# A change to a kernel

A Trainium2 kernel in raw Bass. Each change is traced through the code before it is run; then its result is given, and at the end why.

## The inputs

From the reference program:

~~~python
kernel_name = 'mk_seq_postln_d2_jaxref_r8_4fcd9f'
~~~

The reference program's inputs, by name, type and shape:

~~~text
L0_attn_x: float32 [4, 512, 128]
L0_attn_W_qkv: float32 [384, 128]
L0_attn_W_out: float32 [128, 128]
L0_ffn_shared_w1: float32 [512, 128]
L0_ffn_shared_w2: float32 [128, 512]
L0_ffn_experts_w1: float32 [8, 512, 128]
L0_ffn_experts_w2: float32 [8, 128, 512]
L0_ffn_gate_w: float32 [8, 128]
L1_attn_norm_w: float32 [128]
L1_attn_W_in: float32 [128, 512]
L1_attn_conv_w: float32 [256, 1, 4]
L1_attn_W_x: float32 [256, 96]
L1_attn_W_dt: float32 [64, 256]
L1_attn_b_dt: float32 [256]
L1_attn_A_log: float32 [256, 16]
L1_attn_D_param: float32 [256]
L1_attn_W_out: float32 [256, 128]
L1_ffn_w_router: float32 [128, 8]
L1_ffn_w_gate: float32 [8, 128, 512]
L1_ffn_w_up: float32 [8, 128, 512]
L1_ffn_w_down: float32 [8, 512, 128]
L1_ffn_ws_gate: float32 [128, 512]
L1_ffn_ws_up: float32 [128, 512]
L1_ffn_ws_down: float32 [512, 128]
~~~

## The kernel

This version passes the check below. Parts that the changes do not touch are left out, as marked.

~~~python
import numpy as np
import concourse.bass as bass
from concourse import mybir
from contextlib import ExitStack, contextmanager
F32 = mybir.dt.float32
BF16 = mybir.dt.bfloat16
I32 = mybir.dt.int32
U32 = mybir.dt.uint32
ALU = mybir.AluOpType
ACT = mybir.ActivationFunctionType
AXX = mybir.AxisListType.X
ds = bass.ds
P = 128
D = 128
NB = 4
S = 512
QT = S // P
T = NB * S
NT = T // P
NE = 8
HID = 512
HB = HID // P
ROUTED = (2 * T + NE * (P - 1)) // P
# ... lines 24 to 27 left out
EH = EI // P
# ... lines 29 to 35 left out
NEVER = -3.0e38
class Steps:
    def __init__(self, eng, sem):
        self.eng, self.sem, self.n, self.marks = eng, sem, 0, 0
# ... lines 40 to 43 left out
    def link(self, ins):
        self.mark(ins)
        self.eng.wait_ge(self.sem, self.n)
    @contextmanager
    def loop(self, lo, hi, per):
        base, before = self.n, self.marks
# ... lines 50 to 56 left out
        self.sem, self.base = sem, base
    def at(self, n):
        return self.sem, n + self.base
def build(nc, a, out):
    ctx = ExitStack()
    with ctx:
        def sb(name, shape, dt=F32):
            return ctx.enter_context(nc.sbuf_tensor(name, shape, dt))
        def sem(name):
            return ctx.enter_context(nc.semaphore(name))
# ... lines 67 to 72 left out
        before = sb("before", [P, P])
# ... lines 74 to 76 left out
        w1 = sb("w1", [P, (NE + 1) * HID])
        w2 = sb("w2", [P, (NE + 1) * HID])
        wg = sb("wg", [P, (NE + 1) * HID])
        wu = sb("wu", [P, (NE + 1) * HID])
        wd = sb("wd", [P, (NE + 1) * HID])
# ... lines 82 to 95 left out
        nT_all = sb("nT_all", [P, T])
# ... lines 97 to 104 left out
        logits = sb("logits", [P, NT, NE])
        rank8 = sb("rank8", [P, NE]); rank8i = sb("rank8i", [P, NE], I32)
        slot_row = sb("slot_row", [P, ROUTED]); slot_rowi = sb("slot_rowi", [P, ROUTED], I32)
        eq = sb("eq", [P, NT, NE]); sc = sb("sc", [P, NT, NE]); l2 = sb("l2", [P, NT, NE])
# ... lines 109 to 119 stand in the diff
        lane = sb("lane", [P, PAIRS], BF16); slot_of = sb("slot_of", [P, PAIRS], BF16)
        counti = sb("counti", [P, P], I32); count_up = sb("count_up", [P, P], BF16)
# ... lines 122 to 131 left out
        th, ga, hs, hT = ([wide[:, (2 * j + k) * HID:(2 * j + k + 1) * HID] for k in range(2)] for j in range(4))
# ... lines 133 to 151 left out
        sT = [area(6720 + 2048 * k, HB, S) for k in range(2)]
        base = [wide[:, 0:T], area(0, T)]
# ... lines 154 to 162 left out
        dA = [area(8200 + 1024 * k, EH, S) for k in range(2)]
# ... lines 164 to 174 left out
        ps = ctx.enter_context(nc.psum_tensor("ps", [P, 8, 512], F32))
        def bank(k, n=512):
            return ps[:, k, 0:n]
# ... lines 178 to 184 left out
        def x_seq(b):
            return x_all[:, ds(b * QT * D, QT * D)].rearrange("p (q w) -> p q w", w=D)
        def tiles(ap):
            return ap.rearrange("p (q d) -> p q d", d=D)
# ... lines 189 to 204 left out
        normed_set = layers("normed_set", NB); kept = layers("kept", NB)
        xs_stored = layers("xs_stored", 16 * NB)
        nT_ps = layers("nT_ps", NB); nT_set = layers("nT_set", NB)
        logit_ps = layers("logit_ps", NB); logits_set = layers("logits_set", NB)
        mask_set = layers("mask_set", 1); count_ps = layers("count_ps", 1)
        counts_taken = layers("counts_taken", 1)
# ... lines 211 to 213 left out
        sh_ps = layers("sh_ps", NB * HB); gate_set = layers("gate_set", 0); sT_set = layers("sT_set", NB * HB)
        sy_ps = layers("sy_ps", NB); base_set = layers("base_set", NB)
# ... lines 216 to 219 left out
        hs_set = layers("hs_set", ROUTED); hT_ps = layers("hT_ps", ROUTED)
        hT_set = layers("hT_set", ROUTED); y_ps = layers("y_ps", ROUTED)
# ... lines 222 to 231 left out
        a_set = sem("a_set"); xn_set = sem("xn_set")
# ... lines 233 to 252 left out
        before_ps, tiles_ps = (ps[:, 0, P + k * NT * NE:P + (k + 1) * NT * NE] for k in range(2))
# ... lines 254 to 261 left out
        def _(sp):
# ... lines 263 to 300 left out
            def spread_rows(b):
# ... lines 302 to 306 left out
                for j in range(NS):
# ... lines 308 to 312 left out
                    sp.dma_start(bc_all[j % 4], bc_rows[n:n + 1, :].to_broadcast([P, 2 * S])).then_inc(bc_loaded[j % 4], 16)
# ... lines 314 to 316 left out
            with sp.Fori(0, NB) as b:
                sp.wait_ge(*layer_out[1].at(b + 1))
                sp.dma_start(out[ds(b * S, S), :].rearrange("(q p) d -> p q d", p=P),
                             x_seq(b)).then_inc(out_stored, 16)
            sp.wait_ge(out_stored, 16 * NB)
        @block.tensor
        def _(pe):
            mm_ = nc.tensor.matmul
            tr = nc.tensor.transpose
            pe.wait_ge(ld_att, 64)
            mm_(bank(5, P), wq[:, :], wk[:, :], start=True, stop=True).then_inc(w_ps, 1)
            mm_(bank(6, P), wv[:, :], woT[:, :], start=True, stop=True).then_inc(w_ps, 1)
            pe.wait_ge(consts, 4)
            pe.wait_ge(w_set, 2)
            def project(b):
                pe.wait_ge(xb_loaded, b * 16 + 16)
                for q in range(QT):
                    last = tr(ps[:, 6, q * P:(q + 1) * P], xb[:, q, :], ident[:, :])
                last.then_inc(xbT_ps, 1)
                pe.wait_ge(xbT_set, b + 1)
                mm_(bank(5), wqk[:, :], xbT, start=True, stop=True).then_inc(qm_ps, 1)
# ... lines 338 to 354 stand in the diff
                    mm_(bank(q), qmT[:, q * P:(q + 1) * P], xbT, start=True, stop=True).then_inc(scores_ps, 1)
                pe.wait_ge(v_set, b + 1)
                if not final:
# ... lines 358 to 382 left out
            pe.wait_ge(ld_gate, 32)
# ... lines 384 to 444 stand in the diff
                        expert.clear()
                        return pe.value_load(slot_e[0:1, i:i + 1], min_val=0, max_val=NE * HID)
# ... lines 447 to 449 left out
                def step(m, k):
                    i = m * RING + k
                    x, h, t, y = i + 2, i + 1, i, i - 1
                    if valid(x):
# ... lines 454 to 456 left out
                        tr(bank(0, P), xin[q][:, 0:D], ident[:, :]).then_inc(x_ps[l].sem, 1)
                    if valid(h):
# ... lines 459 to 461 left out
                        wait_pos(pe, hs_set[l], h - 1)
# ... lines 463 to 468 left out
                    if valid(t):
                        p = k % 2
                        pe.wait_ge(*hs_set[l].at(t + 1))
                        wait_pos(pe, hT_set[l], t - 1)
# ... lines 473 to 475 left out
                    if valid(y):
                        p = (k - 1) % 2
                        e = expert_of(y, k - 1)
                        pe.wait_ge(*hT_set[l].at(y + 1))
# ... lines 480 to 487 left out
            pe.wait_ge(diag_set, 2 + EH)
# ... lines 489 to 495 stand in the diff
                    pe.wait_ge(delta_set, x)
                for q in range(QT):
                    last = tr(ps[:, LOOSE[0], q * P:(q + 1) * P], xn[:, q, :], ident[:, :])
                last.then_inc(xn_ps, 1)
            def convolve(x, h):
                pe.wait_ge(xnT_set, x + 1)
# ... lines 502 to 507 stand in the diff
                    last = mm_(bank(LOOSE[h]), w_conv[:, k, h * P:(h + 1) * P], xnT[:, k:k + S], start=(k == 0), stop=(k == KC - 1))
# ... lines 509 to 514 left out
            def project_low(x):
# ... lines 516 to 519 left out
                if x >= 2:
                    pe.wait_ge(*nT_set[1].at(x - 1))
# ... lines 522 to 524 left out
            def project_dt(x):
                pe.wait_ge(dts_set, x + 1)
                if x >= 2:
                    pe.wait_ge(*logits_set[1].at(x - 1))
# ... lines 529 to 602 left out
            for k in (2, 1):
# ... lines 604 to 613 stand in the diff
            steps = Steps(act, act_step)
            def cp(dst, src, **kw):
                return A(dst, src, ACT.Copy, **kw)
            act.wait_ge(w_ps, 1)
            cp(wqk[:, :], bank(5, P)).then_inc(w_set, 1)
            act.wait_ge(w_ps, 2)
            cp(wvo[:, :], bank(6, P)).then_inc(w_set, 1)
            def project(b):
                act.wait_ge(xbT_ps, b + 1)
                cp(xbT, bank(6)).then_inc(xbT_set, 1)
            def values(b):
                act.wait_ge(v_ps, b + 1)
                cp(v_all[:, ds(b * S, S)], bank(6)).then_inc(v_set, 1)
            def router(l, b, k=5):
                act.wait_ge(*nT_ps[l].at(b + 1))
                cp(nT_all[:, b * S:(b + 1) * S], bank(k)).then_inc(nT_set[l].sem, 1)
            def attend(b, first, final):
# ... lines 631 to 641 left out
                for q in range(QT):
                    act.wait_ge(pT_ps, b * QT + (q + 1))
                    cp(pT[q % 2], bank(7)).then_inc(pT_set, 1)
# ... lines 645 to 649 left out
            act.dma_start(w1[:], a["w1"]).then_inc(ld_f0, 16)
            for b in range(1, NB - 1):
# ... lines 652 to 670 stand in the diff
                    A(egap[:, :], gap[:, :], ACT.Exp).then_inc(egap_set[l].sem, 1)
                    if l:
                        act.wait_ge(*gap_set[l].at(2))
                        A(sc[:, :, :], l2[:, :, :], ACT.Exp).then_inc(egap_set[l].sem, 1)
                def step(m, k):
                    i = m * RING + k
                    h, t, y = i + 1, i, i - 1
                    if valid(h):
                        p = (k + 1) % 2
                        act.wait_ge(*h_ps[l].at(h + 1))
                        if l:
                            wait_pos(act, hs_set[l], h - 1)
                            A(th[p], bank(4 + p), ACT.Silu).then_inc(th_set[l].sem, 1)
                        else:
                            wait_pos(act, hT_ps[l], h - 1)
                            A(hs[p], bank(4 + p), ACT.Silu).then_inc(hs_set[l].sem, 1)
                    if valid(t):
# ... lines 688 to 690 left out
                        cp(hT[p], bank(2 + p)).then_inc(hT_set[l].sem, 1)
                    if valid(y):
                        q = (k - 1) % 4
# ... lines 694 to 702 stand in the diff
                for t in range(b * QT, b * QT + QT):
                    last = A(x_tile(t), tile_of(base[1], t), ACT.Identity, bias=pull[:, t:t + 1], scale=inv2[:, 0, t:t + 1])
# ... lines 705 to 707 left out
            A(a_neg[:, :], a_log[:, :], ACT.Exp).then_inc(a_set, 1)
            act.wait_ge(taps_ps, 1)
            cp(w_dt[DTR:DTR + 1, :], ps[DTR:DTR + 1, LOOSE[1], 0:EI]).then_inc(bias_set, 1)
# ... lines 711 to 723 left out
            def take_xnT(x):
                act.wait_ge(xn_ps, x + 1)
                A(xnT[:, KC - 1:KC - 1 + S], bank(LOOSE[0]), ACT.Copy, scale=norm_w[:, 0:1]).then_inc(xnT_set, 1)
# ... lines 727 to 803 left out
            act.preload_act_table(ACT.Exp)
            soft_parts(0)
            soft_log(0)
# ... lines 807 to 816 stand in the diff
        def _(dve):
# ... lines 818 to 823 left out
            def take_logits(l, b, k=6):
                dve.wait_ge(*logit_ps[l].at(b + 1))
                V.tensor_copy(logits[:].rearrange("p t e -> p (t e)")[:, ds(b * QT * NE, QT * NE)],
                              ps[:, k, 0:QT * NE]).then_inc(logits_set[l].sem, 1)
# ... lines 828 to 836 left out
            def norm_apply(l, b):
                dve.wait_ge(*rstd_set[l].at(b + 1))
                for q in range(QT):
                    last = V.tensor_scalar(normed[:, q, :], pre[:, q, :], mv[:, q, 0:1], rstd[:, q:q + 1],
                                           ALU.subtract, ALU.mult)
                last.then_inc(normed_set[l].sem, 1)
# ... lines 843 to 849 stand in the diff
                                                  scalar=rinv[:, q:q + 1], in1=x_tile(b * QT + q),
                                                  op0=ALU.mult, op1=ALU.add)
# ... lines 852 to 857 stand in the diff
                for q in range(QT):
                    dve.wait_ge(scores_ps, b * QT + (q + 1))
                    link(V.reduce_max(mx[:, q:q + 1], bank(q), AXX))
                    V.tensor_scalar(nmx[:, q:q + 1], mx[:, q:q + 1], -SCALE, None, ALU.mult).then_inc(nmax_set, 1)
                if not final:
# ... lines 863 to 870 stand in the diff
            link(V.tensor_copy(rank8[:, :], rank8i[:, :]))
            link(V.tensor_copy(slot_row[:, :], slot_rowi[:, :]))
            link(V.memset(carry[:, :, :], 1.0))
# ... lines 874 to 879 left out
            attend(0, True, False)
# ... lines 881 to 894 stand in the diff
                    return ap.unsqueeze(2).to_broadcast(tok_exp)
                def over_t(ap):
# ... lines 897 to 967 stand in the diff
                    link(V.tensor_tensor(held[:, :], held[:, :], vacant[:, :], ALU.add))
                    link(V.tensor_scalar(held_i[:, :], held[:, :], -1.0, 0.0, ALU.add, ALU.max))
                    link(V.tensor_scalar(source[:, :], held_i[:, :], T - 1, None, ALU.bitwise_and))
# ... lines 971 to 977 stand in the diff
                        link(V.reduce_sum(zsum[:, :], sc[:, :, :], AXX))
                        link(V.tensor_scalar(zsum[:, :], zsum[:, :], 1e-8, 1.0, ALU.mult, ALU.add))
                        link(V.tensor_tensor(den[:, :], zsum[:, :], egap[:, :], ALU.add))
                    else:
# ... lines 982 to 989 stand in the diff
                    if valid(x):
# ... lines 991 to 994 left out
                    if l and valid(h):
                        p = (k + 1) % 2
# ... lines 997 to 1041 stand in the diff
                for k in range(2):
                    for q in range(QT):
                        t = b * QT + q
                        steps.mark(V.scalar_tensor_tensor(out=own[q], in0=tile_of(y_k[k], t), scalar=gates[k][:, t:t + 1],
                                                          in1=own[q], op0=ALU.mult, op1=ALU.add))
# ... lines 1047 to 1052 left out
            def variances(l, g):
# ... lines 1054 to 1057 left out
                V.tensor_scalar(spread[:, 0, first * QT:end * QT], v, LN_EPS, None, ALU.add).then_inc(var_set[l].sem, 1)
            def pull_mean(l, g):
                first, end = GROUPS[l][g]
                own = slice(first * QT, end * QT)
# ... lines 1062 to 1064 left out
            def norm_group(l, g):
                first, end = GROUPS[l][g]
                own = slice(first * QT, end * QT)
                if g == 0:
                    pull_mean(l, g)
                else:
                    dve.wait_ge(*std_set[l].at(g + 1))
                    link(V.tensor_tensor(std_inv[:, own], spread[:, 0, own], inv2[:, 0, own], ALU.mult))
                    V.tensor_tensor(rms[:, own], std_inv[:, own], inv2[:, 1, own], ALU.mult).then_inc(rms_set, 1)
                for b in range(first, end):
                    for t in range(b * QT, b * QT + QT):
                        last = V.tensor_scalar(x_tile(t), tile_of(base[l], t), all_mv[:, t, 0:1], inv2[:, 0, t:t + 1],
                                               ALU.subtract, ALU.mult)
                    last.then_inc(layer_out[l].sem, 1)
            moe(0)
# ... lines 1080 to 1087 stand in the diff
                            w_in[:, 0:EI].unsqueeze(1).to_broadcast([P, KC, EI]), ALU.mult).then_inc(taps_set, 1)
            def hand_over(x):
# ... lines 1090 to 1097 left out
                V.scalar_tensor_tensor(out=delta, in0=ps[:, LOOSE[0]:LOOSE[1] + 1:LOOSE[1] - LOOSE[0], :], scalar=0.0, in1=u2,
                                       op0=ALU.max, op1=ALU.add).then_inc(delta_set, 1)
# ... lines 1100 to 1102 left out
            def gate_sum(b):
                dve.wait_ge(y_sum, b * NS + NS)
                dve.wait_ge(zs_set, b * EH + EH)
                V.tensor_tensor(yg, ps[:, 6:8, :], zs[b % 2], ALU.mult).then_inc(yg_set, 1)
            def add_residual(b):
                dve.wait_ge(o_ps, b + 1)
                if b > 0:
                    dve.wait_ge(*normed_set[1].at(b))
                V.scalar_tensor_tensor(out=pre[:, :, :], in0=x_seq(b), scalar=2.0,
                                       in1=tiles(bank(LOOSE[1])), op0=ALU.mult, op1=ALU.add).then_inc(o_added, 1)
                dve.wait_ge(o_added, b + 1)
                norm_stats(lambda ins: ins.then_inc(stats_set[1].sem, 1))
            def state(n, j, between):
# ... lines 1116 to 1125 left out
                V.tensor_tensor_scan(st[j % 2].rearrange("p h t -> p (h t)"),
                                     dA[j % 2].rearrange("p h t -> p (h t)"),
                                     dbu.rearrange("p h t -> p (h t)"), 0.0,
                                     ALU.mult, ALU.add).then_inc(st_set, 1)
            def states(b):
                after, before = b > 0, b < NB - 1
                for j in range(NS):
                    def between():
                        if after and j == 1:
                            gate_sum(b - 1)
                        if after and j == 4:
                            add_residual(b - 1)
                        if after and j == 10:
                            take_logits(1, b - 1, LOOSE[1])
                    state(b * NS + j, j, between)
                if before:
                    hand_over(b + 1)
                    weigh_input(b + 1)
# ... lines 1144 to 1149 stand in the diff
            norm_group(0, 1)
            hand_over(0)
            weigh_input(0)
            for b in range(NB):
# ... lines 1154 to 1160 stand in the diff
        def _(pool):
            G = nc.gpsimd
# ... lines 1163 to 1167 left out
            G.memset(ones[:, :], 1.0).then_inc(consts, 1)
# ... lines 1169 to 1173 left out
            G.memset(eps[:, 1, :], RMS_EPS).then_inc(consts, 1)
            pool.wait_ge(consts, 4)
            G.memset(dts[DTR:DTR + 1, :], 1.0).then_inc(consts, 1)
            pool.wait_ge(consts, 5)
            G.iota(rank8i[:, :], pattern=[[-1, NE]], base=NE, channel_multiplier=0).then_inc(consts, 1)
            G.iota(counti[:, :], pattern=[[1, P]], base=0, channel_multiplier=0).then_inc(consts, 1)
            G.iota(group_i[:, :], pattern=[[1, PAIRS]], base=0, channel_multiplier=0).then_inc(consts, 1)
            G.iota(row_i[:, :], pattern=[[1, 1]], base=1, channel_multiplier=1).then_inc(consts, 1)
            G.iota(slot_rowi[:, :], pattern=[[P, ROUTED]], base=0, channel_multiplier=0).then_inc(consts, 1)
            def diagonals():
                pool.wait_ge(ld_ss, 16 * 10)
                pool.wait_ge(*kept[0].at(NB))
                pool.wait_ge(*nT_set[0].at(NB))
# ... lines 1187 to 1190 left out
                G.tensor_tensor(bias_diag.rearrange("p (h e) -> p h e", h=EH),
                                ident[:, :].unsqueeze(1).to_broadcast([P, EH, P]),
                                b_dt[:, :].unsqueeze(2).to_broadcast([P, EH, P]), ALU.mult).then_inc(diag_set, 1)
# ... lines 1194 to 1196 left out
            def inverse_std(l, b):
# ... lines 1198 to 1202 left out
                else:
                    link(pw)
                    link(G.tensor_tensor(shift[:, :], mv[:, :, 0], rstd[:, :], ALU.mult))
                    G.tensor_scalar(shift[:, :], shift[:, :], -1.0, None, ALU.mult).then_inc(rstd_set[l].sem, 1)
            def inverse_group(l, g):
                first, end = GROUPS[l][g]
                own = slice(first * QT, end * QT)
# ... lines 1210 to 1215 stand in the diff
                    pool.wait_ge(*normed_set[0].at(b + 1))
                    G.tensor_copy(x_seq(b), normed[:, :, :]).then_inc(kept[0].sem, 1)
# ... lines 1218 to 1220 left out
            def lost_part(x):
# ... lines 1222 to 1224 left out
                G.tensor_tensor(u2, u2, u1, ALU.add).then_inc(soft_fix, 1)
            def states(b):
                for j in range(NS):
# ... lines 1228 to 1232 left out
                    G.tensor_tensor(hc[j % 4], st[j % 2],
                                    bc_all[j % 4][:, S:2 * S].unsqueeze(1).to_broadcast([P, EH, S]), ALU.mult).then_inc(hc_set, 1)
# ... lines 1235 to 1242 left out
                    states(b)
                inverse_std(1, NB - 1)
# ... lines 1245 to 1250 stand in the diff
                    if i < ROUTED:
                        if i >= RING:
# ... lines 1253 to 1261 left out
                                             oob_is_err=False).then_inc(ys_sent[l][y % 4].sem, 16)
            norm_attention()
# ... lines 1264 to 1269 stand in the diff
    import concourse.bacc as bacc
    from concourse.bass_utils import run_bass_kernel_spmd
# ... lines 1272 to 1306 left out
~~~

## The check

Each version is built for the chip and then run in the instruction-level simulator with its race detector on. The run must end, and the outputs must be finite and agree with the reference within bounds. A version can fail by a data race, a semaphore race, a deadlock, NaN or inf, wrong values, a read of memory that it has not written, or a refusal by the build. The simulator fills memory that was never written with NaN and refuses most reads of bytes that still belong to an earlier tile.

## Change 1, to the kernel above

~~~diff
--- before.py
+++ after.py
@@ -109,11 +109,11 @@
         oh = [sb(f"oh{k}", [P, NT, NE]) for k in range(2)]
         mm = [sb(f"mm{k}", [P, NT]) for k in range(2)]
         ms = [sb(f"ms{k}", [P, NT]) for k in range(2)]
-        mask = sb("mask", [P, NT, NE])
+        mask = sb("mask", [P, NE, NT])
         gap = sb("gap", [P, NT]); egap = sb("egap", [P, NT]); den = sb("den", [P, NT]); zsum = sb("zsum", [P, NT])
         gates = [sb(f"gates{k}", [P, NT]) for k in range(2)]
         carry = sb("carry", [P, NE, NT])
-        tot = sb("tot", [P, NE, NT]); incl = sb("incl", [P, NE, NT])
+        incl = sb("incl", [P, NE, NT])
         cnt_i = sb("cnt_i", [P, NE], I32); cnt = sb("cnt", [P, NE]); ends = sb("ends", [P, NE]); offs = sb("offs", [P, NE])
         pos = sb("pos", [P, NT, NE]); posk = sb("posk", [P, NT, NE]); posf = sb("posf", [P, 2, NT])
         posi = sb("posi", [P, PAIRS], I32); lane_i = sb("lane_i", [P, PAIRS], I32); slot_i = sb("slot_i", [P, PAIRS], I32)
@@ -338,17 +338,45 @@
                 for q in range(QT):
                     last = mm_(ps[:, 6, q * P:(q + 1) * P], xbT[:, q * P:(q + 1) * P], wvo[:, :], start=True, stop=True)
                 last.then_inc(v_ps, 1)
-            def router(l, b):
+            def turn_rows(l, b):
                 pe.wait_ge(*normed_set[l].at(b + 1))
                 for q in range(QT):
                     last = tr(ps[:, 5, q * P:(q + 1) * P], normed[:, q, :], ident[:, :])
                 last.then_inc(nT_ps[l].sem, 1)
+            def score_rows(l, b):
                 pe.wait_ge(*nT_set[l].at(b + 1))
                 for q in range(QT):
                     last = mm_(ps[:, 6, q * NE:(q + 1) * NE], nT_all[:, b * S + q * P:b * S + (q + 1) * P], gate[l][:, :],
                                start=True, stop=True)
                 last.then_inc(logit_ps[l].sem, 1)
                 pe.wait_ge(*logits_set[l].at(b + 1))
+            def router(l, b):
+                turn_rows(l, b)
+                score_rows(l, b)
+            def shared_up(l, b, blocks=range(HB)):
+                pe.wait_ge(*nT_set[l].at(b + 1))
+                for j in blocks:
+                    n = b * HB + j
+                    own = slice(NE * HID + j * P, NE * HID + (j + 1) * P)
+                    if l == 0:
+                        if b > 1:
+                            pe.wait_ge(*sT_set[0].at(n - HB + 1))
+                        mm_(bank(4 + j if b else j), w1[:, own], nT_all[:, b * S:(b + 1) * S], start=True, stop=True).then_inc(sh_ps[0].sem, 1)
+                    else:
+                        if n >= 2:
+                            pe.wait_ge(*gate_set[1].at(n - 1))
+                        mm_(bank(4 + j % 2), wg[:, own], nT_all[:, b * S:(b + 1) * S], start=True, stop=True)
+                        mm_(bank(6 + j % 2), wu[:, own], nT_all[:, b * S:(b + 1) * S], start=True, stop=True)\
+                            .then_inc(sh_ps[1].sem, 1)
+            def shared_down(l, b):
+                pe.wait_ge(*sT_set[l].at((b + 1) * HB))
+                if b >= 2:
+                    pe.wait_ge(*base_set[l].at(b - 1))
+                for q in range(QT):
+                    for j in range(HB):
+                        last = mm_(ps[:, 2 + b % 2, q * P:(q + 1) * P], sT[b % 2][:, j, q * P:(q + 1) * P],
+                                   (wd if l else w2)[:, NE * HID + j * D:NE * HID + (j + 1) * D], start=(j == 0), stop=(j == HB - 1))
+                last.then_inc(sy_ps[l].sem, 1)
             def attend(b, first, final):
                 pe.wait_ge(qmT_set, b + 1)
                 for q in range(QT):
@@ -384,61 +412,51 @@
             for b in range(1, NB - 1):
                 attend(b, False, False)
             attend(NB - 1, False, True)
-            router(0, NB - 1)
-            def shared_up(l, b, blocks=range(HB)):
-                pe.wait_ge(*nT_set[l].at(b + 1))
-                for j in blocks:
-                    n = b * HB + j
-                    own = slice(NE * HID + j * P, NE * HID + (j + 1) * P)
-                    if l == 0:
-                        if b > 0:
-                            pe.wait_ge(*sT_set[0].at(n - HB + 1))
-                        mm_(bank(4 + j), w1[:, own], nT_all[:, b * S:(b + 1) * S], start=True, stop=True).then_inc(sh_ps[0].sem, 1)
-                    else:
-                        if n >= 2:
-                            pe.wait_ge(*sT_set[1].at(n - 1))
-                        mm_(bank(4 + j % 2), wg[:, own], nT_all[:, b * S:(b + 1) * S], start=True, stop=True)
-                        mm_(bank(6 + j % 2), wu[:, own], nT_all[:, b * S:(b + 1) * S], start=True, stop=True)\
-                            .then_inc(sh_ps[1].sem, 1)
+            pe.wait_ge(ld_f0, 32)
+            shared_up(0, 0, (0, 1, 2))
+            turn_rows(0, NB - 1)
+            shared_up(0, 0, (3,))
+            score_rows(0, NB - 1)
             def moe(l):
                 wa, wb, wc = ((w1, None, w2), (wg, wu, wd))[l]
                 hbank = (4, 6)
                 pe.wait_ge(*((ld_f0, 32), (ld_f1, 48))[l])
                 def counts():
                     pe.wait_ge(*mask_set[l].at(1))
-                    flat = mask[:, :, :].rearrange("p t e -> p (t e)")
+                    if l == 0:
+                        pe.wait_ge(*sT_set[0].at(HB))
+                    flat = mask[:, :, :].rearrange("p e t -> p (e t)")
                     mm_(before_ps, before[:, :], flat, start=True, stop=True)
                     mm_(tiles_ps, ones[:, :], flat, start=True, stop=True).then_inc(count_ps[l].sem, 1)
-                    pe.wait_ge(*counts_taken[l].at(1))
                 def table():
                     pe.wait_ge(*onehot_set[l].at(1))
                     for g in range(PAIRS):
                         last = mm_(ps[:, 1, 0:2 * ROUTED], lane_oh[:, g, :], marks[:, g, :, :].rearrange("p c s -> p (c s)"),
                                    start=(g == 0), stop=(g == PAIRS - 1))
                     last.then_inc(table_ps[l].sem, 1)
-                def shared_down(b):
-                    pe.wait_ge(*sT_set[l].at((b + 1) * HB))
-                    if b >= 2:
-                        pe.wait_ge(*base_set[l].at(b - 1))
-                    for q in range(QT):
-                        for j in range(HB):
-                            last = mm_(ps[:, 2 + b % 2, q * P:(q + 1) * P], sT[b % 2][:, j, q * P:(q + 1) * P],
-                                       wc[:, NE * HID + j * D:NE * HID + (j + 1) * D], start=(j == 0), stop=(j == HB - 1))
-                    last.then_inc(sy_ps[l].sem, 1)
                 if l == 0:
-                    shared_up(0, 0)
-                shared_up(l, 1, (0, 1))
+                    shared_up(l, 1, (0, 1, 2))
+                else:
+                    shared_up(l, 0, (3,))
                 counts()
-                shared_up(l, 1, (2, 3))
-                shared_down(0)
-                shared_up(l, 2)
-                shared_down(1)
-                shared_up(l, 3)
-                table()
-                shared_down(2)
-                shared_down(3)
+                shared_up(l, 1, (3,) if l == 0 else range(HB))
+                shared_down(l, 0)
+                if l == 0:
+                    shared_up(l, 2)
+                    shared_down(l, 1)
+                    table()
+                    shared_up(l, 3)
+                else:
+                    shared_up(l, 2, (0, 1))
+                    table()
+                    shared_down(l, 1)
                 pe.wait_ge(*expert_set[l].at(1))
-                pe.wait_ge(*base_set[l].at(NB))
+                pe.wait_ge(*counts_taken[l].at(1))
+                pe.wait_ge(*base_set[l].at(2))
+                if l:
+                    pe.wait_ge(*gate_set[1].at(2 * HB + 2))
+                else:
+                    pe.wait_ge(*sT_set[0].at(NB * HB))
                 expert = {}
                 def expert_of(i, k):
                     if isinstance(i, int):
@@ -489,7 +507,10 @@
             for k in range(2):
                 mm_(bank(6 + k), ones[:, :], tap_diag[:, k * 512:(k + 1) * 512], start=True, stop=True)
             mm_(ps[0:DTR + 1, LOOSE[1], 0:EI], ones[:, 0:DTR + 1], bias_diag, start=True, stop=True).then_inc(taps_ps, 1)
-            pe.wait_ge(a_set, 2)
+            pe.wait_ge(*hT_set[0].at(ROUTED))
+            shared_down(0, 2)
+            pe.wait_ge(bias_set, 1)
+            shared_down(0, 3)
             def turn_xn(x):
                 pe.wait_ge(xn_set, x + 1)
                 if x > 0:
@@ -502,6 +523,8 @@
                 if x == 0 and h == 0:
                     pe.wait_ge(taps_set, 1)
                     pe.wait_ge(bias_set, 1)
+                if x == 0 and h == 1:
+                    pe.wait_ge(*base_set[0].at(NB))
                 if h == 1 and x >= 2:
                     pe.wait_ge(o_added, x - 1)
                 for k in range(KC):
@@ -604,10 +627,14 @@
                 add_up(NB * NS - k, NS - k)
             project_out(NB - 1)
             pe.wait_ge(ld_f1, 48)
-            shared_up(1, 0)
+            shared_up(1, 0, (0, 1, 2))
             turn_normed(NB - 1)
             route_out(NB - 1)
             moe(1)
+            shared_up(1, 2, (2, 3))
+            shared_down(1, 2)
+            shared_up(1, 3)
+            shared_down(1, 3)
         @block.scalar
         def _(act):
             A = nc.scalar.activation
@@ -652,19 +679,23 @@
                 attend(b, False, False)
             act.dma_start(w2[:], a["w2"]).then_inc(ld_f0, 16)
             attend(NB - 1, False, True)
-            router(0, NB - 1)
-            def shared_silu(l, b):
-                for j in range(HB):
+            def shared_silu(l, b, blocks=range(HB)):
+                for j in blocks:
                     n = b * HB + j
                     act.wait_ge(*sh_ps[l].at(n + 1))
                     if l == 0:
                         if b >= 2:
                             act.wait_ge(*sy_ps[0].at(b - 1))
-                        A(sT[b % 2][:, j, :], bank(4 + j), ACT.Silu).then_inc(sT_set[0].sem, 1)
+                        A(sT[b % 2][:, j, :], bank(4 + j if b else j), ACT.Silu).then_inc(sT_set[0].sem, 1)
                     else:
                         if n >= 2:
                             act.wait_ge(*sT_set[1].at(n - 1))
-                        A(th[j % 2], bank(4 + j % 2), ACT.Silu).then_inc(gate_set[1].sem, 1)
+                        A(th[j % 2], bank(4 + j % 2), ACT.Silu)
+                        cp(ga[j % 2], bank(6 + j % 2)).then_inc(gate_set[1].sem, 1)
+            act.preload_act_table(ACT.Silu)
+            shared_silu(0, 0, (0, 1, 2))
+            router(0, NB - 1)
+            shared_silu(0, 0, (3,))
             def moe(l):
                 def exp_gaps():
                     act.wait_ge(*gap_set[l].at(1))
@@ -694,9 +725,13 @@
                         act.wait_ge(*y_ps[l].at(y + 1))
                         wait_pos(act, ys_sent[l][q], (m * (RING // 4) + (k - 1) // 4) * 16)
                         cp(yout[q][:, :], bank(1, D)).then_inc(yout_set[l].sem, 1)
-                for b in range(l, NB):
-                    shared_silu(l, b)
+                shared_silu(l, 1)
+                shared_silu(l, 2, (0, 1) if l else range(HB))
                 exp_gaps()
+                if l:
+                    act.wait_ge(*sT_set[1].at(2 * HB + 2))
+                else:
+                    shared_silu(l, 3)
                 slot_steps(act.Fori(0, LOOP_TRIPS), step)
             def last_norm(b):
                 act.wait_ge(pull_set, b + 2)
@@ -807,10 +842,14 @@
             for b in range(NB):
                 states(b)
             act.preload_act_table(ACT.Silu)
-            shared_silu(1, 0)
+            shared_silu(1, 0, (0, 1))
             apply_norm(NB - 1)
             router(1, NB - 1, LOOSE[0])
+            shared_silu(1, 0, (2, 3))
             moe(1)
+            act.wait_ge(*hs_set[1].at(ROUTED))
+            shared_silu(1, 2, (2, 3))
+            shared_silu(1, 3)
             for b in range(NB):
                 last_norm(b)
         @block.vector
@@ -843,7 +882,7 @@
             def reuse(l, b):
                 dve.wait_ge(*xs_stored[l].at(b * 16 + 16))
                 dve.wait_ge(*kept[l].at(b + 1))
-            def attend_norm(b):
+            def attend_norm(b, between=lambda: None):
                 dve.wait_ge(ctx_ps, b * QT + QT)
                 for q in range(QT):
                     last = V.scalar_tensor_tensor(out=pre[:, q, :], in0=ps[:, 4, q * P:(q + 1) * P],
@@ -852,6 +891,7 @@
                 last.then_inc(ctx_added, 1)
                 dve.wait_ge(ctx_added, b + 1)
                 norm_stats(lambda ins: ins.then_inc(stats_set[0].sem, 1))
+                between()
                 norm_apply(0, b)
             ATT_NORM = NORM_STEPS
             def attend(b, first, final):
@@ -863,8 +903,9 @@
                     take_qm(b + 1)
                 if not first:
                     attend_norm(b - 1)
-                    take_logits(0, b - 1)
-                    reuse(0, b - 1)
+                    if not final:
+                        take_logits(0, b - 1)
+                        reuse(0, b - 1)
                 dve.wait_ge(probs_set, b * QT + QT)
                 link(V.reciprocal(rinv, rs))
             dve.wait_ge(consts, 10)
@@ -881,14 +922,32 @@
             for b in range(1, NB - 1):
                 attend(b, False, False)
             attend(NB - 1, False, True)
-            attend_norm(NB - 1)
+            def last_but_one():
+                take_logits(0, NB - 2)
+                reuse(0, NB - 2)
+            EARLY = NT - QT
+            def top_two(t0, t1, done=link):
+                n = t1 - t0
+                own = slice(t0, t1)
+                def over_e(ap):
+                    return ap.unsqueeze(2).to_broadcast([P, n, NE])
+                src = logits
+                for k in range(2):
+                    link(V.reduce_max(mm[k][:, own], src[:, own, :], AXX))
+                    link(V.tensor_tensor(eq[:, own, :], src[:, own, :], over_e(mm[k][:, own]), ALU.is_equal))
+                    link(V.tensor_tensor(sc[:, own, :], eq[:, own, :], rank8[:, :].unsqueeze(1).to_broadcast([P, n, NE]), ALU.mult))
+                    link(V.reduce_max(ms[k][:, own], sc[:, own, :], AXX))
+                    link(V.tensor_tensor(oh[k][:, own, :], sc[:, own, :], over_e(ms[k][:, own]), ALU.is_equal))
+                    if k == 0:
+                        link(V.scalar_tensor_tensor(out=l2[:, own, :].rearrange("p t e -> p (t e)"),
+                                                    in0=oh[0][:, own, :].rearrange("p t e -> p (t e)"), scalar=NEVER,
+                                                    in1=logits[:, own, :].rearrange("p t e -> p (t e)"),
+                                                    op0=ALU.mult, op1=ALU.add))
+                        src = l2
+                done(V.tensor_tensor(mask.rearrange("p e t -> p t e")[:, own, :], oh[0][:, own, :], oh[1][:, own, :], ALU.add))
+            attend_norm(NB - 1, last_but_one)
+            top_two(0, EARLY)
             take_logits(0, NB - 1)
-            def shared_mult(b, *blocks):
-                for j in blocks:
-                    dve.wait_ge(*gate_set[1].at(b * HB + j + 1))
-                    if b >= 2:
-                        dve.wait_ge(*sy_ps[1].at(b - 1))
-                    V.tensor_tensor(sT[b % 2][:, j, :], th[j % 2], bank(6 + j % 2), ALU.mult).then_inc(sT_set[1].sem, 1)
             def moe(l):
                 tok_exp = [P, NT, NE]
                 def over_e(ap):
@@ -897,71 +956,46 @@
                     return ap.unsqueeze(1).to_broadcast(tok_exp)
                 def routing():
                     dve.wait_ge(*logits_set[l].at(NB))
-                    src = logits
-                    for k in range(2):
-                        link(V.reduce_max(mm[k][:, :], src[:, :, :], AXX))
-                        link(V.tensor_tensor(eq[:, :, :], src[:, :, :], over_e(mm[k][:, :]), ALU.is_equal))
-                        link(V.tensor_tensor(sc[:, :, :], eq[:, :, :], over_t(rank8[:, :]), ALU.mult))
-                        link(V.reduce_max(ms[k][:, :], sc[:, :, :], AXX))
-                        link(V.tensor_tensor(oh[k][:, :, :], sc[:, :, :], over_e(ms[k][:, :]), ALU.is_equal))
-                        if k == 0:
-                            link(V.scalar_tensor_tensor(out=l2[:, :, :].rearrange("p t e -> p (t e)"),
-                                                        in0=oh[0][:, :, :].rearrange("p t e -> p (t e)"), scalar=NEVER,
-                                                        in1=logits[:, :, :].rearrange("p t e -> p (t e)"),
-                                                        op0=ALU.mult, op1=ALU.add))
-                            src = l2
-                        yield
-                    V.tensor_tensor(mask[:, :, :], oh[0][:, :, :], oh[1][:, :, :], ALU.add).then_inc(mask_set[l].sem, 1)
+                    top_two(EARLY, NT, lambda ins: ins.then_inc(mask_set[l].sem, 1))
                     V.tensor_tensor(gap[:, :], mm[1][:, :], mm[0][:, :], ALU.subtract).then_inc(gap_set[l].sem, 1)
                     if l:
                         V.tensor_tensor(l2[:, :, :], logits[:, :, :], over_e(mm[0][:, :]),
                                         ALU.subtract).then_inc(gap_set[l].sem, 1)
-                    yield
                     dve.wait_ge(*count_ps[l].at(1))
-                    link(V.tensor_copy(tot[:, :, :], tiles_ps.rearrange("p (t e) -> p e t", e=NE)))
-                    V.tensor_copy(pos[:, :, :].rearrange("p t e -> p (t e)"), before_ps).then_inc(counts_taken[l].sem, 1)
-                    yield
-                    dve.wait_ge(*counts_taken[l].at(1))
                     flat = "p e t -> p (e t)"
-                    link(V.tensor_tensor_scan(incl[:, :, :].rearrange(flat), carry[:, :, :].rearrange(flat),
-                                              tot[:, :, :].rearrange(flat), 0.0, ALU.mult, ALU.add))
+                    link(V.tensor_tensor_scan(incl[:, :, :].rearrange(flat), carry[:, :, :].rearrange(flat), tiles_ps,
+                                              0.0, ALU.mult, ALU.add))
                     link(V.tensor_scalar(cnt_i[:, :], incl[:, :, NT - 1], float(P - 1), None, ALU.add))
                     link(V.tensor_scalar(cnt_i[:, :], cnt_i[:, :], 7, None, ALU.arith_shift_right))
-                    yield
                     link(V.tensor_scalar(cnt[:, :], cnt_i[:, :], float(P), None, ALU.mult))
                     link(V.tensor_tensor_scan(ends[:, :], ones[:, 0:NE], cnt[:, :], 0.0, ALU.mult, ALU.add))
                     link(V.tensor_tensor(offs[:, :], ends[:, :], cnt[:, :], ALU.subtract))
-                    link(V.tensor_tensor(incl[:, :, :], incl[:, :, :], tot[:, :, :], ALU.subtract))
-                    link(V.tensor_tensor(pos[:, :, :], incl[:, :, :].rearrange("p e t -> p t e"),
-                                         pos[:, :, :], ALU.add))
-                    yield
+                    link(V.tensor_tensor(incl[:, :, :].rearrange(flat), incl[:, :, :].rearrange(flat), tiles_ps, ALU.subtract))
+                    V.tensor_tensor(pos[:, :, :], incl[:, :, :].rearrange("p e t -> p t e"),
+                                    before_ps.rearrange("p (e t) -> p t e", e=NE), ALU.add).then_inc(counts_taken[l].sem, 1)
+                    dve.wait_ge(*counts_taken[l].at(1))
                     link(V.tensor_tensor(pos[:, :, :], pos[:, :, :], over_t(offs[:, :]), ALU.add))
                     for k in range(2):
                         link(V.tensor_tensor(posk[:, :, :], pos[:, :, :], oh[k][:, :, :], ALU.mult))
                         link(V.reduce_sum(posf[:, k, :], posk[:, :, :], AXX))
-                    yield
                     link(V.tensor_copy(posi[:, :], posf[:, :, :].rearrange("p k t -> p (k t)")))
                     V.tensor_scalar(lane_i[:, :], posi[:, :], P - 1, None, ALU.bitwise_and)
                     link(V.tensor_scalar(slot_i[:, :], posi[:, :], 7, None, ALU.arith_shift_right))
                     V.tensor_copy(lane[:, :], lane_i[:, :])
                     link(V.tensor_copy(slot_of[:, :], slot_i[:, :]))
-                    yield
                     by_lane, by_slot = [P, PAIRS, P], [P, PAIRS, ROUTED]
                     link(V.tensor_tensor(slot_oh, slot_of[:, :].unsqueeze(2).to_broadcast(by_slot),
                                          count_up[:, 0:ROUTED].unsqueeze(1).to_broadcast(by_slot), ALU.is_equal))
                     V.tensor_tensor(marks[:, :, 0, :], slot_oh, group_no[:, :].unsqueeze(2).to_broadcast(by_slot), ALU.mult)
                     V.tensor_scalar(marks[:, :, 1, :], slot_oh, row_no[:, 0:1], None, ALU.mult)
-                    yield
                     V.tensor_tensor(lane_oh, lane[:, :].unsqueeze(2).to_broadcast(by_lane),
                                     count_up[:, :].unsqueeze(1).to_broadcast(by_lane), ALU.is_equal).then_inc(onehot_set[l].sem, 1)
-                    yield
                     shp = [P, ROUTED, NE]
                     link(V.tensor_tensor(past[:, :, :], slot_row[:, :].unsqueeze(2).to_broadcast(shp),
                                          ends[:, :].unsqueeze(1).to_broadcast(shp), ALU.is_ge))
                     link(V.reduce_sum(slot_ef[:, :], past[:, :, :], AXX))
                     V.tensor_scalar(slot_e[:, :], slot_ef[:, :], float(NE - 1), float(HID),
                                     ALU.min, ALU.mult).then_inc(expert_set[l].sem, 1)
-                    yield
                     dve.wait_ge(*table_ps[l].at(1))
                     V.tensor_copy(vacant[:, :], ps[:, 1, ROUTED:2 * ROUTED])
                     link(V.tensor_scalar(held[:, :], ps[:, 1, 0:ROUTED], float(P), None, ALU.mult))
@@ -971,7 +1005,7 @@
                     link(V.tensor_scalar(vacant[:, :], held[:, :], 0.0, float(BACK), ALU.is_equal, ALU.mult))
                     V.scalar_tensor_tensor(out=dest[:, :], in0=held[:, :], scalar=-1.0, in1=vacant[:, :],
                                            op0=ALU.add, op1=ALU.add).then_inc(idx_set[l].sem, 1)
-                    yield
+                def gating():
                     dve.wait_ge(*egap_set[l].at(1))
                     if l:
                         dve.wait_ge(*egap_set[l].at(2))
@@ -982,8 +1016,6 @@
                         link(V.tensor_scalar(den[:, :], egap[:, :], 1.0, None, ALU.add))
                     link(V.reciprocal(gates[0][:, :], den[:, :]))
                     link(V.tensor_tensor(gates[1][:, :], gates[0][:, :], egap[:, :], ALU.mult))
-                    yield
-                route = routing()
                 def step(m, k):
                     i = m * RING + k
                     x, h = i + 2, i + 1
@@ -997,45 +1029,25 @@
                         dve.wait_ge(*th_set[l].at(h + 1))
                         wait_pos(dve, hT_ps[l], h - 1)
                         V.tensor_tensor(hs[p], th[p], bank(6 + p), ALU.mult).then_inc(hs_set[l].sem, 1)
-                def add_base(b):
-                    dve.wait_ge(*sy_ps[l].at(b + 1))
-                    dve.wait_ge(*(normed_set if l else kept)[l].at(b + 1))
-                    V.tensor_tensor(tiles(base[l][:, b * S:(b + 1) * S]), x_seq(b), tiles(bank(2 + b % 2)),
-                                    ALU.add).then_inc(base_set[l].sem, 1)
-                def go_on(n=1):
-                    for _ in range(n):
-                        next(route)
-                def mult(b, *blocks):
-                    if l:
-                        shared_mult(b, *blocks)
-                go_on(3)
-                mult(1, 0, 1)
-                go_on(3)
-                mult(1, 2, 3)
-                go_on()
-                if l:
-                    add_base(0)
-                go_on(2)
-                mult(2, 0, 1)
-                go_on()
-                if l == 0:
-                    add_base(0)
-                mult(2, 2, 3)
-                add_base(1)
-                go_on()
-                mult(3, 0, 1, 2, 3)
-                go_on()
-                add_base(2)
-                add_base(3)
-                go_on()
+                routing()
+                add_base(l, 0)
+                add_base(l, 1)
+                gating()
                 slot_steps(dve.Fori(0, LOOP_TRIPS), step)
                 if l:
                     for b in range(NB):
+                        if b >= 2:
+                            add_base(l, b)
                         combine(l, b)
                         variances(l, b)
                         if b:
                             pull_mean(l, b - 1)
                     pull_mean(l, NB - 1)
+            def add_base(l, b):
+                dve.wait_ge(*sy_ps[l].at(b + 1))
+                dve.wait_ge(*(normed_set if l else kept)[l].at(b + 1))
+                V.tensor_tensor(tiles(base[l][:, b * S:(b + 1) * S]), x_seq(b), tiles(bank(2 + b % 2)),
+                                ALU.add).then_inc(base_set[l].sem, 1)
             def combine(l, b):
                 own = [tile_of(base[l], b * QT + q) for q in range(QT)]
                 dve.wait_ge(*gathered[l][b % 2].at((b // 2 + 1) * 32))
@@ -1080,8 +1092,6 @@
             reuse(0, NB - 1)
             dve.wait_ge(a_set, 1)
             link(V.tensor_scalar(a_neg[:, :], a_neg[:, :], -1.0, None, ALU.mult))
-            link(V.memset(dA[0][:, 1, 0:1], 0.0))
-            V.memset(dA[1][:, 1, 0:1], 0.0).then_inc(a_set, 1)
             dve.wait_ge(taps_ps, 1)
             V.memset(xnT[:, 0:KC - 1], 0.0)
             V.tensor_tensor(w_conv[:, :, :], ps[:, 6:8, :].rearrange("p b (k e) -> p (b k) e", e=EI),
@@ -1144,6 +1154,11 @@
             combine(0, 0)
             variances(0, 0)
             norm_group(0, 0)
+            add_base(0, 2)
+            add_base(0, 3)
+            dve.wait_ge(*sy_ps[0].at(NB))
+            link(V.memset(dA[0][:, 1, 0:1], 0.0))
+            V.memset(dA[1][:, 1, 0:1], 0.0).then_inc(a_set, 1)
             for b in range(1, NB):
                 combine(0, b)
             variances(0, 1)
@@ -1154,7 +1169,7 @@
                 states(b)
             gate_sum(NB - 1)
             add_residual(NB - 1)
-            shared_mult(0, *range(HB))
+            top_two(0, EARLY)
             take_logits(1, NB - 1, LOOSE[1])
             moe(1)
         @block.gpsimd
@@ -1210,6 +1225,12 @@
                 pool.wait_ge(*var_set[l].at(g + 1))
                 some = slice(0, 2 - l)
                 G.tensor_tensor(inv2[:, some, own], spread[:, some, own], half[:, some, own], ALU.pow).then_inc(std_set[l].sem, 1)
+            def shared_mult(b, blocks=range(HB)):
+                for j in blocks:
+                    pool.wait_ge(*gate_set[1].at(b * HB + j + 1))
+                    if b >= 2:
+                        pool.wait_ge(*sy_ps[1].at(b - 1))
+                    G.tensor_tensor(sT[b % 2][:, j, :], th[j % 2], ga[j % 2], ALU.mult).then_inc(sT_set[1].sem, 1)
             def norm_attention():
                 def one(b):
                     inverse_std(0, b)
@@ -1245,6 +1266,10 @@
             def moe(l):
                 if l == 0:
                     diagonals()
+                else:
+                    shared_mult(0)
+                    shared_mult(1)
+                    shared_mult(2, (0, 1))
                 pool.wait_ge(*idx_set[l].at(1))
                 pool.wait_ge(*xs_stored[l].at(16 * NB))
                 for i in range(ROUTED + RING):
@@ -1264,6 +1289,8 @@
             moe(0)
             state_space()
             moe(1)
+            shared_mult(2, (2, 3))
+            shared_mult(3)
             for g in range(NB):
                 inverse_group(1, g)
 def kernel(**inputs):
~~~

### Trace

1. Hunks in order.
 - Buffers: `mask` becomes `[P, NE, NT]`, and `tot` goes (512 bytes less per partition).
 - PE: `router` splits into `turn_rows` and `score_rows`. `shared_up` and `shared_down` move out. Layer 0, b=0 uses banks 0..3. Layer 1 gates banks 4..7 on `gate_set`.
 - PE: `counts` uses the e-t order and waits `sT_set[0]` at 4. `shared_down` of b=2,3 runs after the slot loop in both layers. The `a_set` 2 wait goes, and `base_set` NB is awaited before the h=1 convolution.
 - ACT: `shared_silu` copies bank 6+j%2 to `ga`, with new block ranges.
 - DVE: `between` in `attend_norm`, `top_two` on tiles 0..11 early, `routing` without yields, `shared_mult` removed, `add_base` of b=2,3 later, the `dA` memsets later.
 - Pool: `shared_mult` into `sT` from `th` and `ga`.

2. Layer 0, b=0, banks 0..3. These were score banks. For the last sequence DVE's `reduce_max` and ACT's exponent must be over. PE's context work needs `pT_set`, which comes after ACT's exponents, and the new matmuls follow on PE. b=1 uses banks 4..7: bank 4 is read before `normed_set` 4, bank 5 before `nT_set` 4, bank 6 before `logits_set` 4 (waited in `score_rows`), and bank 7 before the last `pT_set`. For b=2, n=8 waits `sT_set[0]` 5, the read of n=4. The bank reuse holds.

3. `counts` writes bank 0 columns 128..383. The j=0 Silu read bank 0, and `sT_set[0]` at 4 covers it. Both matmuls start their own group and nothing accumulates, so the second clearing bits is harmless. `table` uses bank 1, also covered. PE waits `counts_taken` before the slot loop transposes into bank 0. DVE's two `tiles_ps` readers and the `before_ps` reader all finish by that increment. `tiles_ps` is one PSUM input per instruction beside SBUF, which is legal.

4. Mask order: `mask.rearrange("p e t -> p t e")[:, own, :]` writes tiles 0..11, then 12..15. The flat e-t product gives `before_ps` viewed back as t-e. `incl - tiles_ps` is the same quantity as the old `incl - tot`. Values agree.

5. Layer 0 late `shared_down`. `hT_set[0]` ROUTED frees banks 2 and 3 of the hT copies. `bias_set` precedes bank 3, which fits LOOSE[1] being 3. `sT[0]` spans 6720..8767 and `sT[1]` 8768..10815. `dA[0][:,1,0:1]` is at 8712 and `dA[1][:,1,0:1]` at 9736, both inside, and the memsets now wait `sy_ps[0]` 4. Other users of that area are left out. PE's lost `a_set` 2 wait: the memset of `dA[1]` is followed by marked combine work whose later link waits for completion, so the scan is covered.

6. Cycle check in layer 0: PE needs `base_set` 4 for h=1; DVE's `add_base(0,3)` needs `sy_ps` 4, given by PE earlier in its order. No cycle there.

7. Layer 1 ring. ACT n=2 waits `sT_set[1]` 1, from the Pool's `shared_mult(0)` after `state_space`. The Pool's last `inverse_std(1, NB-1)` comes before that and needs only DVE statistics. PE n=2 waits `gate_set` 1, given by ACT's first pair. Pool b=2 waits `sy_ps[1]` 1, from `shared_down(1,0)`, which needs `sT_set` 4. All progress. The Pool reads only SBUF (`th`, `ga`), so its lack of a PSUM port does not matter. The slot loop on ACT starts after `sT_set` 10, so `th` is free.

8. Early `top_two` in layer 0. Does DVE know the logits are complete? The order is `norm_stats` (giving `stats_set`), then `between()`:
 `V.tensor_copy(logits..., ps[:, k, ...]).then_inc(logits_set[l].sem, 1)` for b=2,
 then `reuse(0, 2)`, then `norm_apply(0, 3)`, then `link(V.reduce_max(mm[k][:, own], src[:, own, :], AXX))` with own = 0:12. Tiles 8..11 are the ones just copied. Printed waits in between are `xs_stored` 48, `kept` 3 and `rstd_set` 4. The first two stem from normed b=2, and the third from statistics traced before the copy. `logits_set` 3 is awaited only by PE. DVE awaits only `logits_set` NB, in `routing`, after the early read. Four `tensor_scalar` instructions stand between, which on silicon may hide staleness, but no semaphore orders the pair.

9. The layer 1 early call: `take_logits(1, 2)` runs at j=10 of the last states, then `add_residual(3)` increments `o_added` and DVE waits `o_added` 4. Completion of that later Vector instruction covers the copy, so this one closes. The layer 0 call has no such wait.

10. Moved `add_base` in layer 1. For b=2: `add_base(l, b)` issues
 `V.tensor_tensor(tiles(base[l][:, b * S:(b + 1) * S]), x_seq(b), ...).then_inc(base_set[l].sem, 1)`,
 writing base[1] columns 1024..1535. Next, `combine(1, 2)` does `dve.wait_ge(*gathered[l][b % 2].at(...))` with value 64, then at k=0, q=0 a `scalar_tensor_tensor` with `in1=own[q]`, columns 1024..1151. The gather semaphore concerns the expert rows in `y_k`. `base_set[1]` 3 is awaited by nobody on DVE. `steps.mark` comes on the reading instruction and does not wait for the earlier write. The two Vector instructions are adjacent, a true read after write.

11. Does queue order suffice? The Trainium skill's VectorE page says the DRAIN does not make a same-engine read-after-write safe, and a following instruction can read a stale tail. The kernel itself puts `link` or a semaphore wait before such reads (`o_added`, `ctx_added`, `logits_set` NB). Formerly `gating`, with links, stood between `add_base(3)` and any combine. In layer 0 the new `link(V.memset(dA[0]...))` does the same for b=2,3. In layer 1 nothing does, for b=2 and again for b=3.

12. Weighing. No deadlock and no wrong arithmetic appears. Two unordered same-engine reads remain: the early `top_two` on tiles 8..11 of layer 0, met first, and the adjacent `add_base`/`combine` pair in layer 1 at b=2, present on every schedule. With the race detector on, a data race on SBUF is forecast, first at the layer 0 logits. The remaining doubt is how strictly the detector treats two instructions of one Vector queue.

Verdict before the run: it fails with a data race (chance of passing: 12 in 100).

### Result

The version failed with a data race.

~~~text
RaceCondition: Single-core race (core 0)
READ(logits) without proper synchronization with prior op WRITE(logits) which is DVE instruction #114, but this READ is only synchronized with DVE instructions through #113.
Prior Instruction I-4394 : DVE TensorCopy wait:S[logit_ps]>=3 out=[dt.float32@logits_set+64:[[128, 128], [1, 32]]] in=[dt.float32@ps_set+3072:[[4096, 128], [1, 32]]]  update:S[logits_set]++1
Current Instruction I-4402 : DVE TensorReduce out=[dt.float32@mm0_set:[[16, 128], [1, 12]]] in=[dt.float32@logits_set:[[128, 128], [8, 12], [1, 8]]] op=AluOpType.max axis=AxisListType.X  update:S[dve_step]++1
~~~

## Trying a fix

Step 8 found this: the READ in I-4402, `reduce_max` over tiles 0..11, covers `logits_set+64`, written by DVE #114, I-4394, while synchronization reaches only #113. Step 10's adjacent `add_base`/`combine` pair in layer 1 has the same slip for b=2 and b=3.

~~~diff
--- before.py
+++ after.py
@@ -947,4 +947,5 @@
                 done(V.tensor_tensor(mask.rearrange("p e t -> p t e")[:, own, :], oh[0][:, own, :], oh[1][:, own, :], ALU.add))
             attend_norm(NB - 1, last_but_one)
+            dve.wait_ge(*logits_set[0].at(NB - 1))
             top_two(0, EARLY)
             take_logits(0, NB - 1)
@@ -1039,4 +1040,5 @@
                         if b >= 2:
                             add_base(l, b)
+                            dve.wait_ge(*base_set[l].at(b + 1))
                         combine(l, b)
                         variances(l, b)
~~~

The waits for `logits_set[0]` at 3 and `base_set[1]` at 3 and 4 follow the increments of the writes themselves, so the reads come after completion. The next increment of each semaphore is issued after the wait, and no cycle arises. The remaining risk is a fault hidden behind the first, likely in left-out users of `wide` or the `sT` area. Chance of passing: 72 in 100.

The patched version passed the check.

The run confirms that both waits together satisfy the check. Whether the check would have reported step 10's pair as a second fault without its wait is not shown. The first wait cures the reported read. The second, at step 10's pair, was not tested alone, and the patched version was not run on a chip. The early `top_two` and the late `add_base` both stay; only Vector issue past each awaited write is given up. The forecast's remark on `wide` and `sT` guessed at left-out lines.

## Why change 1 failed

A Vector read of what an earlier Vector instruction wrote needs a wait or an explicit drain that covers that write's completion; the Trainium skill's VectorE page says that the DRAIN after every Vector op does not supply it. Before the change, `dve.wait_ge(*logits_set[l].at(NB))` stood ahead of the whole reduction. The page also measured that one intervening Vector instruction removes the staleness, and four `tensor_scalar` stand here, so a chip would likely read correctly (not run).

The trace in hindsight. Step 8 decided it: the copy, the read and the missing wait were all there. Step 2 rests on left-out attention lines, and step 5 takes LOOSE[1] to be 3 and leaves the other users of that area unseen. The result settles step 12's doubt about how strictly the detector treats one Vector queue.

Step 10's pair, `add_base` directly before `combine` in layer 1, was never reported by a run, because the first fault stopped the check and the patched version already has a wait there. The first read of `combine` takes columns 1024 to 1151, not the write's tail, so harm on a chip stays unclear (not run). Step 9 holds: in layer 1 the wait for `o_added` 4 already covers the copy, and the patched version passed with no wait added there.

To carry over. When a Vector reduction is moved ahead of the wait that used to guard its whole input, check that the last write into the part it now reads has completed by a wait or an explicit drain on that engine; waits on earlier work do not cover it.
